# Layer 0 schedule: bias constants split in two and prepared later, bias matmul placed last in the shared down projection, table and first gathers after the shared expert, weight splitting spread over more parts

A Trainium2 kernel in raw Bass, reviewed for correctness before it was run.

## The reference

~~~python
import numpy as np
import jax
import jax.numpy as jnp
def _softmax(x, axis=-1):
    return jax.nn.softmax(x, axis=axis)
def _gelu(x):
    return jax.nn.gelu(x, approximate=True)
def _silu(x):
    return jax.nn.silu(x)
def _sigmoid(x):
    return jax.nn.sigmoid(x)
def _layernorm(x, axis=-1, eps=1e-05):
    m = jnp.mean(x, axis=axis, keepdims=True)
    v = jnp.var(x, axis=axis, keepdims=True)
    return (x - m) / jnp.sqrt(v + eps)
def _scatter_add(tgt, idx, src, axis=0):
    return tgt.at[idx].add(src)
def _segment_sum(src, seg, n):
    return jax.ops.segment_sum(src, seg, n)
kernel_name = 'mk_macaron_d1_jaxref_r8_86c20f'
def setup_inputs(seed: int=0):
    np.random.seed(seed)
    _w = jnp.asarray
    def _L0_attn_setup():
        import jax, jax.numpy as jnp
        import numpy as np
        H = 512
        D = H // 4
        key = jax.random.key(seed)
        k1, k2, k3, k4, k5 = jax.random.split(key, 5)
        x = jax.random.normal(k1, (4, 512, H), dtype=jnp.float32)
        s_in = 1.0 / np.sqrt(H)
        Wqkv = jax.random.normal(k2, (H, 3 * D), dtype=jnp.float32) * s_in
        bqkv = jax.random.normal(k3, (3 * D,), dtype=jnp.float32) * 0.01
        Wo = jax.random.normal(k4, (D, H), dtype=jnp.float32) * (1.0 / np.sqrt(D))
        bo = jax.random.normal(k5, (H,), dtype=jnp.float32) * 0.01
        return {'x': x, 'Wqkv': Wqkv, 'bqkv': bqkv, 'Wo': Wo, 'bo': bo}
    _L0_attn_in = _L0_attn_setup()
    def _L0_ffn_setup():
        import jax, jax.numpy as jnp
        import numpy as np
        DIM = 512
        INTER = 128
        E = 16
        GROUPS = 4
        LIM = 2
        K = 2
        SHARED_INTER = 2 * INTER
        SCALE = 1.0
        key = jax.random.key(seed)
        ks = jax.random.split(key, 16)
        def n(k, shape, s=0.02):
            return jax.random.normal(k, shape, jnp.float32) * s
        return {'x': jax.random.normal(ks[0], (1, 256, DIM), jnp.float32), 'router_w': n(ks[1], (DIM, E)), 'router_b': n(ks[2], (E,)), 'router_bias': n(ks[3], (E,), 1.0), 'ew1': n(ks[4], (E, DIM, INTER)), 'eb1': n(ks[5], (E, INTER)), 'ew2': n(ks[6], (E, DIM, INTER)), 'eb2': n(ks[7], (E, INTER)), 'ew3': n(ks[8], (E, INTER, DIM)), 'eb3': n(ks[9], (E, DIM)), 'sw1': n(ks[10], (DIM, SHARED_INTER)), 'sb1': n(ks[11], (SHARED_INTER,)), 'sw2': n(ks[12], (DIM, SHARED_INTER)), 'sb2': n(ks[13], (SHARED_INTER,)), 'sw3': n(ks[14], (SHARED_INTER, DIM)), 'sb3': n(ks[15], (DIM,))}
    _L0_ffn_in = _L0_ffn_setup()
    _d = {'L0_attn_x': _L0_attn_in['x'], 'L0_attn_Wqkv': _L0_attn_in['Wqkv'], 'L0_attn_bqkv': _L0_attn_in['bqkv'], 'L0_attn_Wo': _L0_attn_in['Wo'], 'L0_attn_bo': _L0_attn_in['bo'], 'L0_ffn_router_w': _L0_ffn_in['router_w'], 'L0_ffn_router_b': _L0_ffn_in['router_b'], 'L0_ffn_router_bias': _L0_ffn_in['router_bias'], 'L0_ffn_ew1': _L0_ffn_in['ew1'], 'L0_ffn_eb1': _L0_ffn_in['eb1'], 'L0_ffn_ew2': _L0_ffn_in['ew2'], 'L0_ffn_eb2': _L0_ffn_in['eb2'], 'L0_ffn_ew3': _L0_ffn_in['ew3'], 'L0_ffn_eb3': _L0_ffn_in['eb3'], 'L0_ffn_sw1': _L0_ffn_in['sw1'], 'L0_ffn_sb1': _L0_ffn_in['sb1'], 'L0_ffn_sw2': _L0_ffn_in['sw2'], 'L0_ffn_sb2': _L0_ffn_in['sb2'], 'L0_ffn_sw3': _L0_ffn_in['sw3'], 'L0_ffn_sb3': _L0_ffn_in['sb3']}
    _x0 = _d['L0_attn_x']
    _d['L0_attn_x'] = jax.random.normal(jax.random.fold_in(jax.random.key(seed), 1), (4, 512, 512), dtype=_x0.dtype)
    del _x0
    return _d
def reference(L0_attn_x, L0_attn_Wqkv, L0_attn_bqkv, L0_attn_Wo, L0_attn_bo, L0_ffn_router_w, L0_ffn_router_b, L0_ffn_router_bias, L0_ffn_ew1, L0_ffn_eb1, L0_ffn_ew2, L0_ffn_eb2, L0_ffn_ew3, L0_ffn_eb3, L0_ffn_sw1, L0_ffn_sb1, L0_ffn_sw2, L0_ffn_sb2, L0_ffn_sw3, L0_ffn_sb3):
    def _L0_attn_ref(x, Wqkv, bqkv, Wo, bo):
        import jax, jax.numpy as jnp
        import numpy as np
        H = 512
        D = H // 4
        B, S, C = x.shape
        d = C // 4
        qkv = jnp.einsum('bsc,cf->bsf', x, Wqkv) + bqkv
        qkv = qkv.reshape(B, S, 3, d)
        q, k, v = (qkv[:, :, 0], qkv[:, :, 1], qkv[:, :, 2])
        scale = 1.0 / jnp.sqrt(jnp.float32(d)).astype(x.dtype)
        attn = jnp.einsum('bqd,bkd->bqk', q, k) * scale
        attn = jax.nn.softmax(attn, axis=-1)
        out = jnp.einsum('bqk,bkd->bqd', attn, v)
        return jnp.einsum('bqd,dc->bqc', out, Wo) + bo
    def _L0_ffn_ref(x, router_w, router_b, router_bias, ew1, eb1, ew2, eb2, ew3, eb3, sw1, sb1, sw2, sb2, sw3, sb3):
        import jax, jax.numpy as jnp
        import numpy as np
        DIM = 512
        INTER = 128
        E = 16
        GROUPS = 4
        LIM = 2
        K = 2
        SHARED_INTER = 2 * INTER
        SCALE = 1.0
        shape = x.shape
        xt = x.reshape(-1, DIM)
        T = xt.shape[0]
        logits = xt @ router_w + router_b
        scores = jax.nn.softmax(logits.astype(jnp.float32), axis=-1) + router_bias
        g = scores.reshape(T, GROUPS, E // GROUPS)
        _, gidx = jax.lax.top_k(g.max(axis=-1), LIM)
        keep = jnp.zeros((T, GROUPS), bool).at[jnp.arange(T)[:, None], gidx].set(True)
        masked = jnp.where(keep[:, :, None], g, -jnp.inf).reshape(T, E)
        _, idx = jax.lax.top_k(masked, K)
        vals = (jnp.take_along_axis(scores, idx, axis=1) * SCALE).astype(x.dtype)
        gate = jnp.zeros((T, E), x.dtype).at[jnp.arange(T)[:, None], idx].add(vals)
        def step(y, p):
            w1, b1, w2, b2, w3, b3, ge = p
            h = jax.nn.silu(xt @ w1 + b1) * (xt @ w2 + b2)
            return (y + ge[:, None] * (h @ w3 + b3), None)
        y, _ = jax.lax.scan(step, jnp.zeros_like(xt), (ew1, eb1, ew2, eb2, ew3, eb3, gate.T))
        z = jax.nn.silu(xt @ sw1 + sb1) * (xt @ sw2 + sb2) @ sw3 + sb3
        return (y + z).reshape(shape)
    x = L0_attn_x
    x = x + 0.5 * _L0_ffn_ref(_layernorm(x, axis=-1), L0_ffn_router_w, L0_ffn_router_b, L0_ffn_router_bias, L0_ffn_ew1, L0_ffn_eb1, L0_ffn_ew2, L0_ffn_eb2, L0_ffn_ew3, L0_ffn_eb3, L0_ffn_sw1, L0_ffn_sb1, L0_ffn_sw2, L0_ffn_sb2, L0_ffn_sw3, L0_ffn_sb3)
    x = x + _L0_attn_ref(_layernorm(x, axis=-1), L0_attn_Wqkv, L0_attn_bqkv, L0_attn_Wo, L0_attn_bo)
    x = x + 0.5 * _L0_ffn_ref(_layernorm(x, axis=-1), L0_ffn_router_w, L0_ffn_router_b, L0_ffn_router_bias, L0_ffn_ew1, L0_ffn_eb1, L0_ffn_ew2, L0_ffn_eb2, L0_ffn_ew3, L0_ffn_eb3, L0_ffn_sw1, L0_ffn_sb1, L0_ffn_sw2, L0_ffn_sb2, L0_ffn_sw3, L0_ffn_sb3)
    return x
_drawn_inputs = setup_inputs
def setup_inputs(seed=0):
    import zlib
    import numpy as np
    out = dict(_drawn_inputs(seed))
    spreads = {}
    factors = {'L0_attn_bqkv': 5.206,
     'L0_attn_bo': 5.815,
     'L0_ffn_router_w': 8.0,
     'L0_ffn_router_b': 198.504,
     'L0_ffn_eb1': 8.0,
     'L0_ffn_eb2': 8.0,
     'L0_ffn_sb1': 33.4,
     'L0_ffn_sb2': 32.104}
    for name, (base, spread) in spreads.items():
        noise = np.random.default_rng([zlib.crc32(name.encode()), seed]).standard_normal(out[name].shape)
        drawn = base * np.exp(spread * noise) if base else spread * noise
        out[name] = jnp.asarray(drawn.astype(out[name].dtype))
    for name, factor in factors.items():
        out[name] = (out[name] * factor).astype(out[name].dtype)
    return out
~~~

## The kernel before

This version passed the check below.

Parts that the change does not touch are left out, as marked.

~~~python
import concourse.bass as bass
from concourse import mybir
from contextlib import ExitStack
P = 128
D = 512
KC = D // P
T = 2048
NT = T // P
G = 4
GT = NT // G
GW = GT * P
E = 16
EG = 4
TOPK = 2
FI = 128
SI = 256
SF = SI // P
HD = 128
EPS = 1e-5
SCALE = float(HD) ** -0.5
NB = (TOPK * T + E * (P - 1)) // P
NBP = NB + 1
RING = 4
WS = 32.0
LOW = -3.0e38
OUTSIDE = 1 << 20
C_ID, C_R, C_B = 0, 128, 256
C_REV16 = C_B + NBP
C_REV4 = C_REV16 + 16
C_THR = C_REV4 + 4
C_TK = C_THR + 16
C_P = C_TK + 32
C_EMOD = C_P + 1
C_MASK = C_EMOD + 1
# ... lines 35 to 37 left out
C_BQKV = C_SB2 + 2
C_RB = C_BQKV + 3
C_RBIAS = C_RB + 16
NKEEP = C_RBIAS + 16
S_TRI, S_SELS, S_SELV, S_B12, S_B3 = 0, 128, 256, 384, 640
NONCE = S_B3 + D
def macaron_kernel(nc, x_in, keep_in, once_in, rw_in, w12_in, w3_in, sw12_in, sw3_in, wqkv_in, wo_in, bo_in, out):
    F32, F16, BF16, I32, U32 = mybir.dt.float32, mybir.dt.float16, mybir.dt.bfloat16, mybir.dt.int32, mybir.dt.uint32
    ALU, ACT, AX = mybir.AluOpType, mybir.ActivationFunctionType, mybir.AxisListType
    with ExitStack() as ctx:
        def sb(name, shape, dt=F32):
            return ctx.enter_context(nc.sbuf_tensor(name, shape, dt))
        def sem(name):
            return ctx.enter_context(nc.semaphore(name))
        bank = [ctx.enter_context(nc.psum_tensor(f"bank{i}", [P, 512], F32)) for i in range(8)]
# ... lines 53 to 60 left out
        b12 = sb("b12", [P, 2 * FI], BF16)
        b3 = sb("b3", [P, D], BF16)
        tri = sb("tri", [P, P], BF16)
        ones = sb("ones", [P, P], BF16)
        sel_sb3 = sb("sel_sb3", [P, P], BF16)
        sel_bv = sb("sel_bv", [P, P], BF16)
        eoh = sb("eoh", [P, NBP], BF16)
        gates = sb("gates", [P, TOPK, NT])
        EIDS = 3
# ... lines 70 to 81 left out
        rinv = sb("rinv", [P, GT])
        s16 = sb("s16", [P, 16 * 6])
        xn = sb("xn", [P, 2, D])
        xT = sb("xT", [P, 3, KC, GW])
        shared = sb("shared", [P, 4 * 512])
        work = sb("work", [P, 5888])
        sh_h = shared[:, 0:1024].rearrange("p (f n) -> p f n", f=SF)
        sh_p = [shared[:, 1536:2048].bitcast(F16).rearrange("p (v n) -> p v n", v=2),
                shared[:, 0:512].bitcast(F16).rearrange("p (v n) -> p v n", v=2)]
        xTp = xT[:, :, :, :].rearrange("p s c n -> p (s c n)").bitcast(F16).rearrange("p (s c v n) -> p s c v n", s=3, c=KC, v=2)
        PIECE = 512
        flat = [w12[:, n * PIECE:(n + 1) * PIECE] for n in range(KC * E * 2 * FI // PIECE)]
        flat += [w3[:, n * PIECE:(n + 1) * PIECE] for n in range(E * D // PIECE)]
        NP = len(flat)
        CUTS = [0, 20, 40, NP]
        W12_FIRST = 16
        raw_at = flat[2:] + [xn[:, n, :] for n in range(2)]
        w12p = w12[:, :].bitcast(F16).rearrange("p (c m) -> p c m", c=KC)
        w3p = w3[:, :].bitcast(F16)
        raw_sw12 = w12[:, 0:KC * 2 * SI].rearrange("p (c n) -> p c n", c=KC)
        raw_sw3 = w12[:, 2048:2048 + SF * D].rearrange("p (f n) -> p f n", f=SF)
        raw_rw = w12[:, 3072:3072 + KC * E].rearrange("p (c n) -> p c n", c=KC)
        sh_u = shared[:, 1024:1536]
        wqkv = work[:, 0:1536].rearrange("p (c n) -> p c n", c=KC)
        wo = work[:, 1536:2048]
        qT, kT = work[:, 2048:2560], work[:, 2560:3072]
        v = work[:, 3072:3584].rearrange("p (t n) -> p t n", t=GT)
        prob = work[:, 3584:4608].rearrange("p (s n) -> p s n", s=2)
        pT = work[:, 4608:5632].rearrange("p (s t n) -> p s t n", s=2, t=GT)
        oT = work[:, 5632:5888].rearrange("p (s n) -> p s n", s=2)
        r32 = [work[:, 5632 + n * TOPK * NT:5632 + (n + 1) * TOPK * NT] for n in range(6)]
# ... lines 113 to 123 left out
        xn_slots = [xn[:, n, :] for n in range(2)] + [work[:, 2048 + n * D:2048 + (n + 1) * D] for n in range(5)]
        ident = keep[:, C_ID:C_ID + P]
        xn_d = [nc.dram_tensor(f"xn_d{l}", [T, D], F32) for l in range(2)]
        y_d = [nc.dram_tensor(f"y_d{l}", [TOPK * T, D], F32) for l in range(2)]
        keep_in_s, once_s, rw_s, x_s = sem("keep_loaded"), sem("once_loaded"), sem("rw_loaded"), [sem(f"x_loaded{g}") for g in range(G)]
        sw12_s, sw3_s, w12_s, w3_s = sem("sw12_loaded"), sem("sw3_loaded"), [sem(f"w12_loaded{n}") for n in range(2)], sem("w3_loaded")
        attw_s, bo_in_s = sem("attn_weights_loaded"), sem("attn_bias_loaded")
        bo_s = sem("attn_bias_added")
        consts_s = sem("consts_ready")
        sb2_s = sem("shared_bias_scaled")
        bn_s = sem("tile_stats_ready")
# ... lines 135 to 173 left out
        LN_ORDER = [("f0", 0), ("f0", 1), ("f0", 2), ("f0", 3), ("a", 0), ("a", 1), ("f1", 0), ("a", 2), ("f1", 1),
                    ("a", 3), ("f1", 2), ("f1", 3)]
        STAT_ORDER = [("f0", g) for g in range(G)] + [("a", 0), ("a", 1), ("a", 2), ("f1", 0), ("a", 3), ("f1", 1), ("f1", 2), ("f1", 3)]
        LN_AT = {(*key, i): GT * n + i for n, key in enumerate(LN_ORDER) for i in range(GT)}
# ... lines 178 to 188 left out
        TR_AT = {key: n for n, key in enumerate(fills)}
        lows = lambda n: sum(key[0] in ("f0", "f1") for key in fills[:n + 1])
        LN_TILE = {n: key for key, n in LN_AT.items()}
        XN_AT = [j % len(xn_slots) if j < NT else j % 2 for j in range(GT * len(LN_ORDER))]
# ... lines 193 to 196 left out
        XT_SLOT = {("f0", g): g % 3 for g in range(G)} | {("a", g): 2 for g in range(G)} | {("f1", g): g % 3 for g in range(G)}
        SPLITS = [(raw_rw, rw[:, :, 0, :], rw[:, :, 1, :])]
        SPLITS += [(raw_sw12[:, c, :], sw12[:, c, 0, :], sw12[:, c, 1, :]) for c in range(KC)]
        SPLITS += [(raw_sw3[:, f, :], sw3[:, f, 0, :], sw3[:, f, 1, :]) for f in range(SF)]
        SMALL = len(SPLITS)
# ... lines 202 to 219 left out
        SH = lambda l, g: l * G + g
# ... lines 221 to 226 left out
        YIN_AT = [0, 1, 2, 3, 6, 7, 4, 5] + [0, 1, 6, 7] * 2 + [t % len(yin) for t in range(NT)]
# ... lines 228 to 231 left out
        def _(sp):
# ... lines 233 to 246 left out
            sp.dma_start(raw_sw12, sw12_in).then_inc(sw12_s, 16)
            sp.dma_start(work[:, 0:NONCE], once_in).then_inc(once_s, 16)
            sp.dma_start(x[:, GT:2 * GT, :], xv[:, GT:2 * GT, :]).then_inc(x_s[1], 16)
            sp.dma_start(raw_sw3, sw3_in).then_inc(sw3_s, 16)
            sp.dma_start(bo[:, :], bo_in).then_inc(bo_in_s, 16)
            for g in range(2, G):
                sp.dma_start(x[:, g * GT:(g + 1) * GT, :], xv[:, g * GT:(g + 1) * GT, :]).then_inc(x_s[g], 16)
            sp.wait_ge(wlo_s, SMALL)
            n12, head = KC * E * 2 * FI, W12_FIRST * PIECE
            sp.dma_start(w12[:, 2 * PIECE:2 * PIECE + head], w12_in[:, 0:head]).then_inc(w12_s[0], 16)
            sp.wait_ge(trc_s, NT)
# ... lines 258 to 266 left out
            for l in range(2):
                for t in range(NT):
                    load_results(l, t)
        @block.gpsimd
        def _(pool):
            def rsqrt(n):
                pool.wait_ge(var_s, n + 1)
                pool.tensor_tensor(rstd[:, n, :], veps[:, n, :], mhalf[:, :], ALU.pow).then_inc(rstd_s, 1)
            def shared_part(l, g):
                u = SH(l, g)
                for f in range(SF):
                    pool.wait_ge(shact_s, u * 2 * SF + 2 * f + 2)
                    pool.tensor_tensor(sh_h[:, f, :], sh_h[:, f, :], sh_u, ALU.mult).then_inc(shmul_s, 1)
                    pool.wait_ge(shhi_s, u * SF + f + 1)
                    pool.tensor_tensor(sh_p[f][:, 1, :], sh_h[:, f, :], sh_p[f][:, 0, :], ALU.subtract).then_inc(shlo_s, 1)
                if g == G - 1:
                    first_gathers(l)
                for i in range(GT):
                    t = g * GT + i
                    pool.wait_ge(zc_s, u * GT + i + 1)
                    pool.tensor_tensor(x[:, t, :], x[:, t, :], sh_z[:, i % 2, :], ALU.add).then_inc(zadd_s, 1)
            last_token, last_result = pool.to_reg(T - 1), pool.to_reg(TOPK * T - 1)
            def gather(l, b, s):
                pool.tensor_copy(gi[:, s:s + 1], gidx[:, bass.ds(b, 1)]).then_inc(gi_s, 1)
                pool.wait_ge(gi_s, b + (l * NB + 1))
                pool.sem_inc(started_s)
                pool.indirect_dma_start(xg[:, s, :], None, xn_d[l][:, :], bass.IndirectOffsetOnAxis(ap=gi[:, s:s + 1], axis=0),
                                        bounds_check=last_token, oob_is_err=False).then_inc(got_s[s], 16)
            def scatter(l, b, s):
                pool.wait_ge(yo_s, l * NB + b + 1)
                pool.tensor_copy(si[:, s:s + 1], sidx[:, bass.ds(b, 1)]).then_inc(si_s, 1)
                pool.wait_ge(si_s, b + (l * NB + 1))
                pool.sem_inc(started_s)
                pool.indirect_dma_start(y_d[l][:, :], bass.IndirectOffsetOnAxis(ap=si[:, s:s + 1], axis=0), yo[:, s, :], None,
                                        bounds_check=last_result, oob_is_err=False).then_inc(put_s[s], 16)
            def first_gathers(l):
                pool.wait_ge(index_s, l + 1)
                for s in range(len(xn_slots)):
# ... lines 305 to 315 left out
                    if b + RING < NB:
                        pool.wait_ge(gT_s, l * NB + b + 1)
                        gather(l, b + RING, b % RING)
                    scatter(l, b, b % RING)
            def attn_bias(g):
                for i in range(GT):
                    t = g * GT + i
                    pool.wait_ge(xn_s, LN_AT["a", g, i] + 1)
                    pool.tensor_tensor(x[:, t, :], x[:, t, :], bo[:, :], ALU.add).then_inc(bo_s, 1)
            pool.memset(mhalf[:, :], -0.5).then_inc(mhalf_s, 1)
            pool.wait_ge(mhalf_s, 1)
            for n in range(G):
                rsqrt(n)
            for g in range(G):
                shared_part(0, g)
            experts(0)
            pool.wait_ge(bo_in_s, 16)
            rsqrt(STAT_ORDER.index(("a", 0)))
            rsqrt(STAT_ORDER.index(("a", 1)))
            for g in range(G):
                attn_bias(g)
                if g + 2 < G:
                    rsqrt(STAT_ORDER.index(("a", g + 2)))
                rsqrt(STAT_ORDER.index(("f1", g)))
            for g in range(G):
                shared_part(1, g)
            experts(1)
        @block.scalar
        def _(act):
            def copy_T(kind, g, i):
                k = TR_AT[kind, g, i]
                act.wait_ge(tr_s, k + 1)
                if kind == "p":
                    dst = pT[:, i % 2, :, :]
                else:
                    dst = xT[:, XT_SLOT[kind, g], :, i * P:(i + 1) * P]
                if kind in ("f0", "f1"):
                    dst = xTp[:, XT_SLOT[kind, g], :, 0, i * P:(i + 1) * P]
                if kind in ("f0", "f1"):
                    t = g * GT + i
                    slot = XN_AT[LN_AT[kind, g, i]]
                    act.dma_start(xn_d[int(kind[1])][t * P:(t + 1) * P, :], xn_slots[slot]).then_inc(xn_out[slot], 16)
                nc.scalar.activation(dst, bank[k % 2][:, :].rearrange("p (c n) -> p c n", c=KC), ACT.Copy).then_inc(trc_s, 1)
            def shared_part(l, g, beside_gate_up=(), beside_down=(), pieces=()):
                u = SH(l, g)
                spread = lambda q: [high_piece(SMALL + j) for j in list(pieces)[q * len(pieces) // 8:(q + 1) * len(pieces) // 8]]
                beside_down = list(beside_down)
                def high_part(f):
                    act.wait_ge(shmul_s, u * SF + f + 1)
                    nc.scalar.activation(sh_p[f][:, 0, :], sh_h[:, f, :], ACT.Copy).then_inc(shhi_s, 1)
                for m in range(2 * SF):
                    act.wait_ge(gu_s, u * 2 * SF + m + 1)
                    f = m // 2
                    if m % 2 == 0:
                        if u:
                            act.wait_ge(z_s, u * GT)
                        nc.scalar.activation(sh_h[:, f, :], bank[3][:, :], ACT.Silu, bias=keep[:, C_SB1 + f:C_SB1 + f + 1],
                                             scale=1.0 / WS).then_inc(shact_s, 1)
                    else:
                        if u or f:
                            act.wait_ge(shmul_s, u * SF + f)
                        nc.scalar.activation(sh_u, bank[4][:, :], ACT.Identity, bias=keep[:, C_SB2 + f:C_SB2 + f + 1]).then_inc(shact_s, 1)
                    for tile in share(beside_gate_up, m):
                        copy_T(*tile)
# ... lines 380 to 385 left out
                for i in range(GT):
                    n = u * GT + i
                    act.wait_ge(z_s, n + 1)
                    if n >= 2:
                        act.wait_ge(zadd_s, n - 1)
# ... lines 391 to 394 left out
            def attn_copies(g, n):
                act.wait_ge(qkv_s, 3 * g + n + 1)
                if n < 2:
                    nc.scalar.activation([qT, kT][n], bank[3 + n][:, :], ACT.Identity, bias=keep[:, C_BQKV + n:C_BQKV + n + 1]).then_inc(qkvc_s, 1)
                else:
                    nc.scalar.activation(v, bank[5][:, :].rearrange("p (t n) -> p t n", t=GT), ACT.Copy).then_inc(qkvc_s, 1)
# ... lines 401 to 432 left out
            def block_act(l, b, s):
                q = l * NB + b
                act.wait_ge(egu_s, q + 1)
                nc.scalar.activation(e_silu[:, s, :], bank[3 + s][:, 0:FI], ACT.Silu, scale=1.0 / WS).then_inc(esilu_s, 1)
            def block_copy_T(l, b, s):
                act.wait_ge(gT_s, b + (l * NB + 1))
# ... lines 439 to 446 left out
            def high_piece(j):
                weights_ready(act, j)
                if j >= SMALL + 2:
                    act.wait_ge(wlo_s, j - 1)
                nc.scalar.activation(SPLITS[j][1], SPLITS[j][0], ACT.Copy, scale=WS).then_inc(whi_s, 1)
            def high_parts(first, n):
                for j in range(first, first + n):
                    high_piece(j)
            act.dma_start(keep[:, :], keep_in).then_inc(keep_in_s, 16)
            act.wait_ge(keep_in_s, 16)
            for i in range(2):
                copy_T("f0", 0, i)
            high_parts(0, 1)
            for i in range(2, GT):
                copy_T("f0", 0, i)
            high_parts(1, SMALL - 1)
            act.wait_ge(sb2_s, 1)
            shared_part(0, 0, [("f0", g, i) for g in (1, 2) for i in range(GT)], [("f0", 3, i) for i in range(GT)])
            router_exp(0)
            for g in range(1, G):
                shared_part(0, g, pieces=range(CUTS[g - 1], CUTS[g]))
            experts(0)
            for i in range(GT):
                copy_T("a", 0, i)
            for g in range(G):
                attention(g)
            shared_part(1, 0, (), [("f1", 3, i) for i in range(GT)])
            router_exp(1)
            for g in range(1, G):
                shared_part(1, g)
            experts(1)
            for t in range(NT):
                act.wait_ge(comb_s, NT + t + 1)
                act.dma_start(out[t * P:(t + 1) * P, :], x[:, t, :]).then_inc(out_s, 16)
            act.wait_ge(out_s, 16 * NT)
        @block.tensor
        def _(pe):
            def bank_free(k):
                if k >= 2:
                    pe.wait_ge(trc_s, k - 1)
                    if lows(k - 2):
                        pe.wait_ge(trlo_s, lows(k - 2))
            def product(o, lhs, rhs, start, stop):
                for l_part, r_part in ((0, 0), (0, 1), (1, 0)):
                    ins = pe.matmul(o, lhs(l_part), rhs(r_part), start=start and l_part + r_part == 0, stop=stop and l_part == 1)
                return ins
            def fill_T(kind, g, i):
                k = TR_AT[kind, g, i]
# ... lines 495 to 518 left out
            def shared_part(l, g, beside_gate_up=(), beside_down=()):
# ... lines 520 to 523 left out
                if u == 0:
                    pe.wait_ge(wlo_s, 1 + KC)
                for m in range(2 * SF):
                    if u * 2 * SF + m >= 2:
                        pe.wait_ge(shact_s, u * 2 * SF + m - 1)
                    col = (m // 2) * P + (m % 2) * SI
                    for c in range(KC):
                        ins = product(bank[3 + m % 2][:, :], lambda v: sw12[:, c, v, col:col + P], lambda v: src[:, c, v, :],
                                      c == 0, c == KC - 1)
                    ins.then_inc(gu_s, 1)
                    for tile in share(beside_gate_up, m):
                        fill(*tile)
                def down(i, f):
                    n = u * GT + i
                    o = bank[5 + n % 3][:, :]
                    if f == 0:
                        if n >= 3:
                            pe.wait_ge(zc_s, n - 2)
                        if l and g == 0 and n % 3 == 2:
                            pe.wait_ge(att_s, NT)
                        pe.matmul(o, sel_sb3[:, :], b3[:, :], start=True, stop=False)
                    lhs, rhs = sh_p[f][:, :, i * P:(i + 1) * P], sw3[:, f, :, :]
                    pe.wait_ge(shhi_s, u * SF + f + 1)
                    pe.matmul(o, lhs[:, 0, :], rhs[:, 0, :], start=False, stop=False)
                    pe.matmul(o, lhs[:, 0, :], rhs[:, 1, :], start=False, stop=False)
                    pe.wait_ge(shlo_s, u * SF + f + 1)
                    ins = pe.matmul(o, lhs[:, 1, :], rhs[:, 0, :], start=False, stop=(f == SF - 1))
                    if f == SF - 1:
                        ins.then_inc(z_s, 1)
                        if beside_down:
                            fill(*beside_down.pop(0))
                if u == 0:
                    pe.wait_ge(wlo_s, SMALL)
                    pe.wait_ge(consts_s, 1)
                for i, f in ((0, 0), (1, 0), (2, 0), (0, 1), (1, 1), (2, 1), (3, 0), (3, 1)):
                    down(i, f)
                flush()
            def prefix(l):
                chosen = work[:, 4480:4608].bitcast(BF16)
                pe.wait_ge(chosen_s, l + 1)
                pe.wait_ge(trlo_s, NT * (l + 1))
                pe.matmul(bank[0][:, 0:NT * E], tri[:, :], chosen, start=True, stop=True)
                pe.matmul(bank[1][:, 0:NT * E], ones[:, :], chosen, start=True, stop=True).then_inc(prefix_s, 1)
            def table(l):
                ohr = work[:, 0:2048].bitcast(BF16)
                obv = work[:, 2048:2048 + 48 * 32].bitcast(BF16)
                pe.wait_ge(onehot_s, l + 1)
                for n in range(TOPK * NT):
                    ins = pe.matmul(bank[0][:, 0:2 * NBP], ohr[:, n * P:(n + 1) * P], obv[:, n * 2 * NBP:(n + 1) * 2 * NBP],
                                    start=(n == 0), stop=(n == TOPK * NT - 1))
                ins.then_inc(table_s, 1)
            def qkv(g, n):
# ... lines 576 to 580 left out
                if n < 2:
                    for c in range(KC):
                        ins = pe.matmul(bank[3 + n][:, :], wqkv[:, c, n * HD:(n + 1) * HD], src[:, c, :], start=(c == 0), stop=(c == KC - 1))
                    ins.then_inc(qkv_s, 1)
                    return
                if g:
                    pe.wait_ge(qkvc_s, 3 * g)
                for i in range(GT):
                    for c in range(KC):
                        ins = pe.matmul(bank[5][:, i * P:(i + 1) * P], src[:, c, i * P:(i + 1) * P], wqkv[:, c, 2 * HD:3 * HD],
                                        start=(c == 0), stop=False)
                    ins = pe.matmul(bank[5][:, i * P:(i + 1) * P], sel_bv[:, :], b12[:, 0:HD], start=False, stop=True)
                ins.then_inc(qkv_s, 1)
            def scores(g, i):
                if i == 0:
                    pe.wait_ge(qkvc_s, 3 * g + 2)
                if i >= 2:
                    pe.wait_ge(exp_s, g * GT + i - 1)
                pe.matmul(bank[3 + i % 2][:, :], qT[:, i * P:(i + 1) * P], kT, start=True, stop=True).then_inc(sc_s, 1)
            def probs_T(g, i):
                k = TR_AT["p", g, i]
# ... lines 602 to 615 left out
            def out_proj(g, i):
                n = g * GT + i
                pe.wait_ge(pvc_s, n + 1)
                if n:
                    pe.wait_ge(att_s, n)
                pe.matmul(bank[7][:, :], oT[:, i % 2, :], wo, start=True, stop=True).then_inc(o_s, 1)
            def attention(g):
                qkv(g, 0)
# ... lines 624 to 678 left out
            def block_down(l, b, s, e):
# ... lines 680 to 683 left out
                pe.matmul(o, eoh[:, bass.ds(b, 1)].to_broadcast([P, P]), b3[:, :], start=True, stop=False)
                product(o, lambda v: e_hT[:, s, v, :], lambda v: w3p[:, bass.ds(e * (2 * D) + v * D, D)], False, True).then_inc(ed_s, 1)
            def experts(l):
                pe.wait_ge(index_s, l + 1)
                if l == 0:
                    pe.wait_ge(wlo_s, SMALL + NP)
                block_T(l, 0, 0)
                def step(b, s, r, e, e_before):
                    block_gate_up(l, b, s, e)
                    if not (isinstance(b, int) and b == NB - 1):
                        block_T(l, b + 1, r)
                    if e_before is not None:
                        block_down(l, b - 1, 1 - s, e_before)
                    block_h_T(l, b, s)
# ... lines 698 to 700 left out
                pe.wait_ge(zc_s, NT * (l + 1))
                step(0, 0, 1, ids[0], None)
                for b in range(1, first):
                    step(b, b % 2, (b + 1) % RING, ids[b], ids[b - 1])
                with pe.Fori(0, (NB - 1) // turn) as n:
                    b = n * turn + first
                    ids = experts_of(b - 1, turn + 1)
                    for u in range(turn):
                        step(b + u, (first + u) % 2, (first + u + 1) % RING, ids[u + 1], ids[u])
                ids = experts_of(NB - 2, 2)
                step(NB - 1, 0, None, ids[1], ids[0])
                block_down(l, NB - 1, 0, ids[1])
            pe.wait_ge(keep_in_s, 16)
            for i in range(GT):
                fill("f0", 0, i)
            flush()
            shared_part(0, 0, [("f0", g, i) for g in (1, 2) for i in range(GT)], [("f0", 3, i) for i in range(GT)])
            shared_part(0, 1)
            prefix(0)
            shared_part(0, 2)
            table(0)
            shared_part(0, 3)
            experts(0)
            for i in range(GT):
                fill("a", 0, i)
            pe.wait_ge(attw_s, 32)
            for g in range(G):
                attention(g)
            shared_part(1, 0, (), [("f1", 3, i) for i in range(GT)])
            shared_part(1, 1)
            prefix(1)
            shared_part(1, 2)
            table(1)
            shared_part(1, 3)
            experts(1)
        @block.vector
        def _(ve):
            steps = [0]
            beside = []
            def settle(ins):
                steps[0] += 1
                ins.then_inc(vstep, 1)
                if beside and steps[0] % 3 < 2:
                    low_parts(beside.pop(0), 1)
                ve.wait_ge(vstep, steps[0])
            def kc(c, n):
                return keep[:, c:c + n]
            def combine(l, t):
                n = l * NT + t
                ve.wait_ge(yin_s[YIN_AT[n]], yin_count(n))
                y = yin[YIN_AT[n]]
                settle(ve.scalar_tensor_tensor(out=x[:, t, :], in0=y[:, 0, :], scalar=gates[:, 0, t:t + 1],
                                               in1=x[:, t, :], op0=ALU.mult, op1=ALU.add))
                ve.scalar_tensor_tensor(out=x[:, t, :], in0=y[:, 1, :], scalar=gates[:, 1, t:t + 1],
                                        in1=x[:, t, :], op0=ALU.mult, op1=ALU.add).then_inc(comb_s, 1)
            def low_part(kind, g, i):
                k = TR_AT[kind, g, i]
                ve.wait_ge(trc_s, k + 1)
                to = xTp[:, XT_SLOT[kind, g], :, :, i * P:(i + 1) * P]
                ve.tensor_tensor(to[:, :, 1, :], bank[k % 2][:, :].rearrange("p (c n) -> p c n", c=KC), to[:, :, 0, :],
                                 ALU.subtract).then_inc(trlo_s, 1)
            def low_parts(first, n):
                for j in range(first, first + n):
                    weights_ready(ve, j)
                    ve.wait_ge(whi_s, j + 1)
                    w, high, low = SPLITS[j]
                    ve.scalar_tensor_tensor(out=low, in0=w, scalar=WS, in1=high, op0=ALU.mult, op1=ALU.subtract).then_inc(wlo_s, 1)
            def tile_stats(kind, g, i):
                if kind == "f0":
# ... lines 770 to 775 left out
            def group_stats(kind, g):
# ... lines 777 to 780 left out
                settle(ins)
                ve.tensor_scalar(veps[:, n, :], mv[:, n, :, 1], EPS, None, ALU.add).then_inc(var_s, 1)
            def stats(kind, g):
                for i in range(GT):
                    tile_stats(kind, g, i)
                group_stats(kind, g)
            def normalize(kind, g, i):
# ... lines 788 to 794 left out
                ve.tensor_scalar(xn_slots[XN_AT[j]], x[:, g * GT + i, :], mv[:, n, i, 0:1], rstd[:, n, i:i + 1], ALU.subtract,
                                 ALU.mult).then_inc(xn_s, 1)
            def attention(g):
                def row_max(i):
                    ve.wait_ge(sc_s, g * GT + i + 1)
                    settle(ve.tensor_reduce(nmax[:, i:i + 1], bank[3 + i % 2][:, :], AX.X, ALU.max))
                    ve.tensor_scalar(nmax[:, i:i + 1], nmax[:, i:i + 1], -SCALE, None, ALU.mult).then_inc(nmax_s, 1)
                def add(i):
                    t = g * GT + i
# ... lines 804 to 807 left out
                    ve.scalar_tensor_tensor(out=x[:, t, :], in0=bank[7][:, :], scalar=rinv[:, i:i + 1], in1=x[:, t, :],
                                            op0=ALU.mult, op1=ALU.add).then_inc(att_s, 1)
                def combine_ahead(tiles):
                    if g + 2 < G:
# ... lines 812 to 855 left out
            NE = NT * E
            A = [work[:, n * NE:(n + 1) * NE] for n in range(8)]
            te = lambda a: a.rearrange("p (t e) -> p t e", e=E)
            S3 = [P, NT, E]
            def route_choose(l, pieces=()):
                lg, tmp, sc, ms = A[0], A[1], A[2], A[3]
                oh = [A[4], A[5]]
# ... lines 863 to 867 left out
                settle(ve.tensor_reduce(red, te(lg), AX.X, ALU.max))
                ve.tensor_tensor(te(lg), te(lg), red.unsqueeze(2).to_broadcast(S3), ALU.subtract).then_inc(lb_s, 1)
                ve.wait_ge(ex_s, l + 1)
                beside.extend(pieces)
# ... lines 872 to 897 left out
            def route_slots(l):
                oh = [A[4], A[5]]
                tot = [work[:, 6 * NE + n * 384:6 * NE + (n + 1) * 384].rearrange("p (t e) -> p t e", e=E) for n in range(2)]
                PAD = 8
# ... lines 902 to 939 left out
                NK = TOPK * NT
# ... lines 941 to 946 left out
                settle(ve.tensor_tensor(obv[:, :, 0, :], ob, kc(C_TK, NK).unsqueeze(2).to_broadcast(shb), ALU.mult))
                ve.tensor_scalar(obv[:, :, 1, :], ob, keep[:, C_P:C_P + 1], None, ALU.mult).then_inc(onehot_s, 1)
            def route_index(l):
                tk, pos, row, none = (work[:, 64 * n:64 * n + NBP] for n in range(4))
# ... lines 951 to 964 left out
            def block_h(l, b, s):
                ve.wait_ge(esilu_s, b + (l * NB + 1))
                ve.tensor_tensor(e_h[:, s, :], e_silu[:, s, :], bank[3 + s][:, FI:2 * FI], ALU.mult).then_inc(eh_s, 1)
            def block_hT(l, b, s):
                ve.wait_ge(ehT_s, b + (l * NB + 1))
                settle_step(ve.tensor_copy(e_hT[:, s, 0, :], bank[5][:, 0:P]), l, b)
                ve.tensor_tensor(e_hT[:, s, 1, :], bank[5][:, 0:P], e_hT[:, s, 0, :], ALU.subtract).then_inc(ehTc_s, 1)
            def settle_step(ins, l, b):
                ins.then_inc(ehhi_s, 1)
                ve.wait_ge(ehhi_s, b + (l * NB + 1))
            def block_low(l, b, s):
                ve.wait_ge(gTc_s, b + (l * NB + 1))
                ve.tensor_tensor(xgT[:, s, :, 1, :], bank[s][:, :].rearrange("p (c n) -> p c n", c=KC), xgT[:, s, :, 0, :],
                                 ALU.subtract).then_inc(glo_s, 1)
            def block_out(l, b, r):
                ve.wait_ge(ed_s, b + (l * NB + 1))
                if not (l == 0 and isinstance(b, int) and b < RING):
                    ve.wait_ge(put_s[r], ring_count(l, b, r))
                ve.tensor_copy(yo[:, r, :], bank[6 + r % 2][:, :]).then_inc(yo_s, 1)
            def experts(l):
                def step(b, r):
                    block_h(l, b, r % 2)
                    if not (isinstance(b, int) and b == NB - 1):
                        block_low(l, b + 1, (r + 1) % 2)
                    if not (isinstance(b, int) and b == 0):
                        block_out(l, b - 1, (r - 1) % RING)
                    block_hT(l, b, r % 2)
                first = 2 * RING - 2
                last = (NB - 1 - first) // RING * RING + first
                block_low(l, 0, 0)
                for b in range(first):
                    step(b, b % RING)
                with ve.Fori(0, (last - first) // RING) as n:
                    b = n * RING + first
                    for u in range(RING):
                        step(b + u, (first + u) % RING)
                for b in range(last, NB):
                    step(b, b % RING)
                block_out(l, NB - 1, (NB - 1) % RING)
            stats("f0", 0)
            for i in range(GT):
                normalize("f0", 0, i)
            low_part("f0", 0, 0)
            low_part("f0", 0, 1)
            low_parts(0, 1)
            low_part("f0", 0, 2)
            low_part("f0", 0, 3)
            ve.tensor_scalar(kc(C_SB2, SF), kc(C_SB2, SF), WS, None, ALU.mult).then_inc(sb2_s, 1)
            low_parts(1, KC)
            stats("f0", 1)
            for i in range(GT):
                normalize("f0", 1, i)
            stats("f0", 2)
            low_part("f0", 1, 0)
            low_part("f0", 1, 1)
            for i in range(GT):
                normalize("f0", 2, i)
            low_part("f0", 1, 2)
            low_part("f0", 1, 3)
            once = lambda c, n: work[:, c:c + n]
            ve.wait_ge(once_s, 16)
            ve.wait_ge(keep_in_s, 16)
            ve.tensor_copy(tri[:, :], once(S_TRI, P))
            ve.tensor_copy(sel_sb3[:, :], once(S_SELS, P))
            ve.tensor_copy(sel_bv[:, :], once(S_SELV, P))
            settle(ve.memset(ones[:, :], 1.0))
            raw = once(S_B12, 2 * FI + D)
            NR = 2 * FI + D
            hi = work[:, 4608:4608 + NR // 2].bitcast(BF16)
            mid = work[:, 5120:5120 + NR // 2].bitcast(BF16)
            acc = work[:, 1280:1280 + NR]
            settle(ve.tensor_copy(hi, raw))
            settle(ve.tensor_tensor(raw, raw, hi, ALU.subtract))
            settle(ve.tensor_copy(mid, raw))
            settle(ve.tensor_tensor(raw, raw, mid, ALU.subtract))
            for m, c in ((C_MASK, slice(0, 2 * FI)), (C_MASK3, slice(2 * FI, NR))):
                m = [keep[:, m + n:m + n + 1] for n in range(3)]
                settle(ve.tensor_scalar(acc[:, c], hi[:, c], m[0], None, ALU.mult))
                settle(ve.scalar_tensor_tensor(out=acc[:, c], in0=mid[:, c], scalar=m[1], in1=acc[:, c], op0=ALU.mult, op1=ALU.add))
                settle(ve.scalar_tensor_tensor(out=acc[:, c], in0=raw[:, c], scalar=m[2], in1=acc[:, c], op0=ALU.mult, op1=ALU.add))
            settle(ve.tensor_copy(b12[:, :], acc[:, 0:2 * FI]))
            ve.tensor_copy(b3[:, :], acc[:, 2 * FI:NR]).then_inc(consts_s, 1)
            low_parts(1 + KC, SF)
            stats("f0", 3)
            for i in range(GT):
                low_part("f0", 2, i)
            for i in range(GT):
                normalize("f0", 3, i)
            for i in range(GT):
                low_part("f0", 3, i)
            for s in range(2, len(xn_slots)):
                ve.wait_ge(xn_out[s], 16 * stores_from(s, range(NT)))
            route_choose(0, range(SMALL + CUTS[0], SMALL + CUTS[1]))
            assert not beside
            beside += range(SMALL + CUTS[1], SMALL + CUTS[2])
            route_slots(0)
            assert not beside
            route_index(0)
            low_parts(SMALL + CUTS[2], NP - CUTS[2])
            experts(0)
            for i in range(GT):
                combine(0, i)
                tile_stats("a", 0, i)
            group_stats("a", 0)
            for i in range(GT):
                normalize("a", 0, i)
# ... lines 1071 to 1076 left out
            for i in range(GT):
                normalize("f1", G - 1, i)
                if i:
                    low_part("f1", G - 1, i - 1)
            low_part("f1", G - 1, GT - 1)
            route_choose(1)
            route_slots(1)
# ... lines 1084 to 1087 left out
def kernel(**inputs):
# ... lines 1089 to 1142 left out
    ins = [nc.dram_tensor(k, v.shape, mybir.dt.from_np(v.dtype), kind="ExternalInput").ap() for k, v in arrays.items()]
    out = nc.dram_tensor("out", (T, D), mybir.dt.float32, kind="ExternalOutput").ap()
# ... lines 1145 to 1148 left out
~~~

## The change

The change lets the tensor engine start the first shared down projection before the bias constants are ready. The `sel_sb3`/`b3` matmul becomes the last of each accumulation group, and `b3` is prepared apart from `b12` by a helper, `bias_parts`. The vector engine first does the statistics, normalisation and low parts that other engines wait for, and leaves `tri`, `sel_bv`, `ones` and `b12` until later. In layer 0 the routing table and the first gathers move behind the last shared part, and the scalar engine's weight pieces are spread as 20, 10 and 10, with the last 8 afterwards.

~~~diff
--- before.py
+++ after.py
@@ -93,8 +93,9 @@
         flat = [w12[:, n * PIECE:(n + 1) * PIECE] for n in range(KC * E * 2 * FI // PIECE)]
         flat += [w3[:, n * PIECE:(n + 1) * PIECE] for n in range(E * D // PIECE)]
         NP = len(flat)
         CUTS = [0, 20, 40, NP]
+        PART_AT = [0, 20, 30, 40]
         W12_FIRST = 16
         raw_at = flat[2:] + [xn[:, n, :] for n in range(2)]
         w12p = w12[:, :].bitcast(F16).rearrange("p (c m) -> p c m", c=KC)
         w3p = w3[:, :].bitcast(F16)
@@ -278,9 +279,9 @@
                     pool.wait_ge(shact_s, u * 2 * SF + 2 * f + 2)
                     pool.tensor_tensor(sh_h[:, f, :], sh_h[:, f, :], sh_u, ALU.mult).then_inc(shmul_s, 1)
                     pool.wait_ge(shhi_s, u * SF + f + 1)
                     pool.tensor_tensor(sh_p[f][:, 1, :], sh_h[:, f, :], sh_p[f][:, 0, :], ALU.subtract).then_inc(shlo_s, 1)
-                if g == G - 1:
+                if l == 1 and g == G - 1:
                     first_gathers(l)
                 for i in range(GT):
                     t = g * GT + i
                     pool.wait_ge(zc_s, u * GT + i + 1)
@@ -327,8 +328,9 @@
             for n in range(G):
                 rsqrt(n)
             for g in range(G):
                 shared_part(0, g)
+            first_gathers(0)
             experts(0)
             pool.wait_ge(bo_in_s, 16)
             rsqrt(STAT_ORDER.index(("a", 0)))
             rsqrt(STAT_ORDER.index(("a", 1)))
@@ -463,9 +465,10 @@
             act.wait_ge(sb2_s, 1)
             shared_part(0, 0, [("f0", g, i) for g in (1, 2) for i in range(GT)], [("f0", 3, i) for i in range(GT)])
             router_exp(0)
             for g in range(1, G):
-                shared_part(0, g, pieces=range(CUTS[g - 1], CUTS[g]))
+                shared_part(0, g, pieces=range(PART_AT[g - 1], PART_AT[g]))
+            high_parts(SMALL + CUTS[2], NP - CUTS[2])
             experts(0)
             for i in range(GT):
                 copy_T("a", 0, i)
             for g in range(G):
@@ -540,22 +543,22 @@
                         if n >= 3:
                             pe.wait_ge(zc_s, n - 2)
                         if l and g == 0 and n % 3 == 2:
                             pe.wait_ge(att_s, NT)
-                        pe.matmul(o, sel_sb3[:, :], b3[:, :], start=True, stop=False)
                     lhs, rhs = sh_p[f][:, :, i * P:(i + 1) * P], sw3[:, f, :, :]
                     pe.wait_ge(shhi_s, u * SF + f + 1)
-                    pe.matmul(o, lhs[:, 0, :], rhs[:, 0, :], start=False, stop=False)
+                    pe.matmul(o, lhs[:, 0, :], rhs[:, 0, :], start=(f == 0), stop=False)
                     pe.matmul(o, lhs[:, 0, :], rhs[:, 1, :], start=False, stop=False)
                     pe.wait_ge(shlo_s, u * SF + f + 1)
-                    ins = pe.matmul(o, lhs[:, 1, :], rhs[:, 0, :], start=False, stop=(f == SF - 1))
+                    pe.matmul(o, lhs[:, 1, :], rhs[:, 0, :], start=False, stop=False)
                     if f == SF - 1:
-                        ins.then_inc(z_s, 1)
+                        if n == 0:
+                            pe.wait_ge(consts_s, 1)
+                        pe.matmul(o, sel_sb3[:, :], b3[:, :], start=False, stop=True).then_inc(z_s, 1)
                         if beside_down:
                             fill(*beside_down.pop(0))
                 if u == 0:
                     pe.wait_ge(wlo_s, SMALL)
-                    pe.wait_ge(consts_s, 1)
                 for i, f in ((0, 0), (1, 0), (2, 0), (0, 1), (1, 1), (2, 1), (3, 0), (3, 1)):
                     down(i, f)
                 flush()
             def prefix(l):
@@ -717,10 +720,10 @@
             shared_part(0, 0, [("f0", g, i) for g in (1, 2) for i in range(GT)], [("f0", 3, i) for i in range(GT)])
             shared_part(0, 1)
             prefix(0)
             shared_part(0, 2)
+            shared_part(0, 3)
             table(0)
-            shared_part(0, 3)
             experts(0)
             for i in range(GT):
                 fill("a", 0, i)
             pe.wait_ge(attw_s, 32)
@@ -1003,8 +1006,22 @@
                 block_out(l, NB - 1, (NB - 1) % RING)
             stats("f0", 0)
             for i in range(GT):
                 normalize("f0", 0, i)
+            once = lambda c, n: work[:, c:c + n]
+            def bias_parts(dst, col, n, mask):
+                raw = once(col, n)
+                hi, mid = (work[:, c:c + n // 2].bitcast(BF16) for c in (4608, 4864))
+                acc = work[:, 1280:1280 + n]
+                m = [keep[:, mask + k:mask + k + 1] for k in range(3)]
+                settle(ve.tensor_copy(hi, raw))
+                settle(ve.tensor_tensor(raw, raw, hi, ALU.subtract))
+                settle(ve.tensor_copy(mid, raw))
+                settle(ve.tensor_tensor(raw, raw, mid, ALU.subtract))
+                settle(ve.tensor_scalar(acc, hi, m[0], None, ALU.mult))
+                settle(ve.scalar_tensor_tensor(out=acc, in0=mid, scalar=m[1], in1=acc, op0=ALU.mult, op1=ALU.add))
+                settle(ve.scalar_tensor_tensor(out=acc, in0=raw, scalar=m[2], in1=acc, op0=ALU.mult, op1=ALU.add))
+                return ve.tensor_copy(dst, acc)
             low_part("f0", 0, 0)
             low_part("f0", 0, 1)
             low_parts(0, 1)
             low_part("f0", 0, 2)
@@ -1020,39 +1037,25 @@
             for i in range(GT):
                 normalize("f0", 2, i)
             low_part("f0", 1, 2)
             low_part("f0", 1, 3)
-            once = lambda c, n: work[:, c:c + n]
+            stats("f0", 3)
+            low_parts(1 + KC, SF)
+            low_part("f0", 2, 0)
+            low_part("f0", 2, 1)
+            low_part("f0", 2, 2)
+            low_part("f0", 2, 3)
+            for i in range(GT):
+                normalize("f0", 3, i)
             ve.wait_ge(once_s, 16)
-            ve.wait_ge(keep_in_s, 16)
+            ve.tensor_copy(sel_sb3[:, :], once(S_SELS, P))
+            bias_parts(b3[:, :], S_B3, D, C_MASK3).then_inc(consts_s, 1)
+            for i in range(GT):
+                low_part("f0", 3, i)
             ve.tensor_copy(tri[:, :], once(S_TRI, P))
-            ve.tensor_copy(sel_sb3[:, :], once(S_SELS, P))
             ve.tensor_copy(sel_bv[:, :], once(S_SELV, P))
-            settle(ve.memset(ones[:, :], 1.0))
-            raw = once(S_B12, 2 * FI + D)
-            NR = 2 * FI + D
-            hi = work[:, 4608:4608 + NR // 2].bitcast(BF16)
-            mid = work[:, 5120:5120 + NR // 2].bitcast(BF16)
-            acc = work[:, 1280:1280 + NR]
-            settle(ve.tensor_copy(hi, raw))
-            settle(ve.tensor_tensor(raw, raw, hi, ALU.subtract))
-            settle(ve.tensor_copy(mid, raw))
-            settle(ve.tensor_tensor(raw, raw, mid, ALU.subtract))
-            for m, c in ((C_MASK, slice(0, 2 * FI)), (C_MASK3, slice(2 * FI, NR))):
-                m = [keep[:, m + n:m + n + 1] for n in range(3)]
-                settle(ve.tensor_scalar(acc[:, c], hi[:, c], m[0], None, ALU.mult))
-                settle(ve.scalar_tensor_tensor(out=acc[:, c], in0=mid[:, c], scalar=m[1], in1=acc[:, c], op0=ALU.mult, op1=ALU.add))
-                settle(ve.scalar_tensor_tensor(out=acc[:, c], in0=raw[:, c], scalar=m[2], in1=acc[:, c], op0=ALU.mult, op1=ALU.add))
-            settle(ve.tensor_copy(b12[:, :], acc[:, 0:2 * FI]))
-            ve.tensor_copy(b3[:, :], acc[:, 2 * FI:NR]).then_inc(consts_s, 1)
-            low_parts(1 + KC, SF)
-            stats("f0", 3)
-            for i in range(GT):
-                low_part("f0", 2, i)
-            for i in range(GT):
-                normalize("f0", 3, i)
-            for i in range(GT):
-                low_part("f0", 3, i)
+            ve.memset(ones[:, :], 1.0)
+            settle(bias_parts(b12[:, :], S_B12, 2 * FI, C_MASK))
             for s in range(2, len(xn_slots)):
                 ve.wait_ge(xn_out[s], 16 * stores_from(s, range(NT)))
             route_choose(0, range(SMALL + CUTS[0], SMALL + CUTS[1]))
             assert not beside
~~~

## The check

The check is the build for the chip, then a run in the instruction-level simulator with its race detector on. The run must end, and the outputs must be finite and agree with the reference within bounds. The ways it can end:

A. it passes
B. a data race: two accesses to the same memory (SBUF, PSUM or DRAM) that nothing orders, a PSUM bank conflict among them
C. a semaphore race: a wait that different increments can meet, or an increment or clear that is not ordered with a wait and can change what the wait sees
D. deadlock or hang: instructions wait on each other for ever, whether the build finds the cycle, the simulator stops, or the run times out
E. NaN or inf turns up in an output or on the way
F. wrong values: finite, but they differ from the reference by more than the check allows
G. a read of memory that was never written or still holds another tile's data, or an access out of bounds
H. the build refuses the kernel: no space, an operand or instruction that the hardware rules do not allow, or a check of the builder such as low-precision accumulation
I. the chip stops the program with an error

## The review, before the run

**Down projection (PE).** The first product of a group now has `start=(f == 0)`, and the bias matmul closes it with `start=False, stop=True` and increments `z_s`. Tiles 0 to 2 use three different banks. Tile 3 returns to tile 0's bank behind `pe.wait_ge(zc_s, n - 2)`. The first bias matmul is `down(0, 1)` with n = 0, and it has `pe.wait_ge(consts_s, 1)`. `sel_sb3` is written before `b3` on the in-order vector queue. Safe.

**Deadlock on `consts_s`.** Before signalling it, the vector engine needs the copies of f0 groups 1 and 2 and the slots for `normalize("f0", 3, i)`. Tiles j = 12..15 reuse the slots of j = 5..8. All those fills and copies happen beside gate/up, before any `down`. Fill k = 10 needs `low_part("f0", 2, 0)`, which now comes earlier. No cycle.

**Weight pieces.** NP = 32 + 16 = 48. ACT issues 0–20, 20–30, 30–40, then 40–48, still in order. `route_slots(0)` may wait for pieces 30–39 from ACT part 3, and in part 3 piece j waits for low part j − 2, not for its own. Piece 42 needs low part 40, which follows `route_index`, hence `table(0)`, which PE reaches after part 3. No cycle.

**Gathers.** With `table(0)` after `shared_part(0, 3)`, the old place of `first_gathers(0)` would block the z additions. It moves after them, so this closes. Layer 1 keeps both old orders.

**Removed `keep_in_s` wait.** ACT waits for it before its first `copy_T`, and the vector engine has waited on `trc_s`. The `C_SB2` scaling already relied on this path. Safe.

**`tri`, `ones`, `sel_bv`, `b12`.** PE reads them only after `chosen_s`, behind the settled `b12` copy. Same-engine dependent steps in `bias_parts` are settled. `acc` at 1280 and the raw columns are clear of the xn slots at 2048–4608.

**Scratch `hi` and `mid` (least trusted).** They sit at `work[4608]` and `work[4864]`. The definition of `sh_z` is not shown, but its place can be inferred.
- It needs 2 × 512 fp32 words, 4 KiB per partition.
- The visible large tensors already take about 210.5 KB. The Trainium skill's SBUF page puts about 208 KiB (212,992 bytes) at a kernel's disposal, so a separate tensor does not fit.
- It cannot be in `shared`. The next part rewrites `sh_h` and `sh_u` without waiting for the last additions.
- `xn` and all three `xT` slots are live.
- In `work`, routing takes 0–2048 and beyond, xn slots take 2048–4608, and `r32` starts at 5632.

What remains is `work[:, 4608:5632]`, exactly 1024 words. The old scratch at 4608 and 5120 fits inside it, and was safe because every `down` waited for `consts_s`, signalled after all bias work.

The new `b3` pass is still safe, since no z exists before `consts_s`. The `b12` pass is not. It runs after `consts_s` and writes 4608–4736 and 4864–4992, both in `sh_z[:, 0, :]`.

Its only late wait is through `low_part("f0", 3, 3)`, on `trc_s` = 16. By then ACT has waited for `zadd_s` ≥ 2 (n = 3), which covers additions 0 and 1. Addition 2 reads `sh_z[:, 0, :]` on the pool engine, and nothing orders it before the vector write. Nor does anything make ACT's copy of z tile 4 into the same slot wait for the `b12` pass: it waits only for `z_s` ≥ 5 and `zadd_s` ≥ 3. In time the accesses may miss each other, so values may be right, but the order is missing and the race detector should report it.

Chances: A 20, B 66, C 2, D 5, E 1, F 3, G 2, H 1, I 0.

Forecast: B

## The result

The version failed with a data race.

~~~text
RaceCondition: Single-core race (core 0)
WRITE(work) without proper synchronization with prior op READ(work) which is Pool instruction #17, but this WRITE is only synchronized with Pool instructions through #16.
Prior Instruction I-163 :  PL TensorTensor wait:S[shared_out_copied]>=3 out=[dt.float32@x_set+1024:[[8192, 128], [1, 512]]] in=[dt.float32@x_set+1024:[[8192, 128], [1, 512]], dt.float32@work_set+4608:[[5888, 128], [1, 512]]] op=AluOpType.add  update:S[shared_added]++1
Current Instruction I-8519 : DVE TensorCopy out=[dt.bfloat16@work_set+9216:[[11776, 128], [1, 256]]] in=[dt.float32@work_set+384:[[5888, 128], [1, 256]]]  update:S[vector_step]++1
~~~

## The repair

A later version passed the same check. Against the failing version:

~~~diff
--- before.py
+++ after.py
@@ -1002,21 +1002,21 @@
                     for u in range(RING):
                         step(b + u, (first + u) % RING)
                 for b in range(last, NB):
                     step(b, b % RING)
                 block_out(l, NB - 1, (NB - 1) % RING)
             stats("f0", 0)
             for i in range(GT):
                 normalize("f0", 0, i)
             once = lambda c, n: work[:, c:c + n]
-            def bias_parts(dst, col, n, mask):
+            def bias_parts(dst, col, n, mask, scratch):
                 raw = once(col, n)
-                hi, mid = (work[:, c:c + n // 2].bitcast(BF16) for c in (4608, 4864))
+                hi, mid = (work[:, c:c + n // 2].bitcast(BF16) for c in scratch)
                 acc = work[:, 1280:1280 + n]
                 m = [keep[:, mask + k:mask + k + 1] for k in range(3)]
                 settle(ve.tensor_copy(hi, raw))
                 settle(ve.tensor_tensor(raw, raw, hi, ALU.subtract))
                 settle(ve.tensor_copy(mid, raw))
                 settle(ve.tensor_tensor(raw, raw, mid, ALU.subtract))
                 settle(ve.tensor_scalar(acc, hi, m[0], None, ALU.mult))
                 settle(ve.scalar_tensor_tensor(out=acc, in0=mid, scalar=m[1], in1=acc, op0=ALU.mult, op1=ALU.add))
                 settle(ve.scalar_tensor_tensor(out=acc, in0=raw, scalar=m[2], in1=acc, op0=ALU.mult, op1=ALU.add))
@@ -1042,25 +1042,25 @@
             low_parts(1 + KC, SF)
             low_part("f0", 2, 0)
             low_part("f0", 2, 1)
             low_part("f0", 2, 2)
             low_part("f0", 2, 3)
             for i in range(GT):
                 normalize("f0", 3, i)
             ve.wait_ge(once_s, 16)
             ve.tensor_copy(sel_sb3[:, :], once(S_SELS, P))
-            bias_parts(b3[:, :], S_B3, D, C_MASK3).then_inc(consts_s, 1)
+            bias_parts(b3[:, :], S_B3, D, C_MASK3, (1792, 4608)).then_inc(consts_s, 1)
             for i in range(GT):
                 low_part("f0", 3, i)
             ve.tensor_copy(tri[:, :], once(S_TRI, P))
             ve.tensor_copy(sel_bv[:, :], once(S_SELV, P))
             ve.memset(ones[:, :], 1.0)
-            settle(bias_parts(b12[:, :], S_B12, 2 * FI, C_MASK))
+            settle(bias_parts(b12[:, :], S_B12, 2 * FI, C_MASK, (1792, 1920)))
             for s in range(2, len(xn_slots)):
                 ve.wait_ge(xn_out[s], 16 * stores_from(s, range(NT)))
             route_choose(0, range(SMALL + CUTS[0], SMALL + CUTS[1]))
             assert not beside
             beside += range(SMALL + CUTS[1], SMALL + CUTS[2])
             route_slots(0)
             assert not beside
             route_index(0)
             low_parts(SMALL + CUTS[2], NP - CUTS[2])
~~~

## Why

The fault is the scratch memory of the `b12` pass: `hi, mid = (work[:, c:c + n // 2].bitcast(BF16) for c in (4608, 4864))`, run by `settle(bias_parts(b12[:, :], S_B12, 2 * FI, C_MASK))`. When it runs, those words can still hold shared-expert output that has not yet been added to `x`.

The message identifies both sides.
- The vector write goes to bf16 offset 9216, which is fp32 word 4608. It covers 256 elements and reads from word 384. `S_B12` is 384 and `2 * FI` is 256, so this is `ve.tensor_copy(hi, raw)` of the `b12` pass.
- The pool read is the addition `pool.tensor_tensor(x[:, t, :], x[:, t, :], sh_z[:, i % 2, :], ALU.add)`. Offset 1024 in `x` is 2 × 512, so the tile is 2. The wait for 3 equals `u * GT + i + 1` with u = 0 and i = 2.
- Its input starts at word 4608 of `work`, so `sh_z[:, 0, :]` is 4608 to 5119. `hi` (4608–4735) and `mid` (4864–4991) both lie inside it.

The missing order can be counted.
- Before the `b12` pass, the vector engine's last visible wait on progress elsewhere is `ve.wait_ge(trc_s, k + 1)` in `low_part("f0", 3, 3)`.
- The scalar engine makes that copy beside the down projection of the first shared part. There it waits `act.wait_ge(zadd_s, n - 1)`, which for n = 3 means two additions.
- The vector engine is therefore ordered after the additions of tiles 0 and 1 and not after that of tile 2. This fits "only synchronized with Pool instructions through #16" against instruction #17.

Before the change the same region was safe. All bias work ended in one `consts_s` increment, and `pe.wait_ge(consts_s, 1)` stood ahead of every `down`. No output tile could exist while the scratch was in use. The change signals `consts_s` after `b3` alone and prepares `b12` later, but kept the scratch in the same region.

The cure is the `scratch` argument, together with `(1792, 1920)` in the `b12` call. Each of its parts takes 128 words, so `hi` is 1792–1919 and `mid` 1920–2047. They end where the `xn` slots in `work` begin, at 2048. They also lie above `acc` (1280–1535) and the loaded constants, which end at `NONCE` = 1152. The two accesses no longer share a byte, so no order is needed. This removes the fault rather than hiding it from the detector.

The new pair for `b3`, `(1792, 4608)`, does not remove the reported race. The `b3` pass still writes 4608, and may. The first `z_s` increment comes from a matmul behind `pe.wait_ge(consts_s, 1)`, and `consts_s` follows the `b3` pass.

The repair leaves the bias matmul's position, `PART_AT`, and the moved `table(0)` and `first_gathers(0)` as they were, and the later version passed with them. They are not at fault.

Not settled: whether values would have come out wrong, since the run stopped at the race. No run reported the mirror hazard that the review also raised, in which the scalar engine copies tile 4's output into the same slot while `b12` scratch is live. The code points against it. The scalar engine runs `router_exp(0)` before `shared_part(0, 1)`, and that step works on what `route_choose(0)` signals with `lb_s`, which the vector engine reaches after the settled `b12` pass. The body of `router_exp` is left out, so its wait on `lb_s` is inferred.

## On a chip

It could do harm on a chip: the Trainium skill's "Trainium Architecture — The Big Picture" says the engines run in parallel and that unsynchronised access to the same memory is a real hazard. If the vector write came first, tile 2 of `x` would receive bf16 scratch bits in columns 0–127, and in columns 256–383 from `mid`. The code shows that nothing prevents this, but no timing shown says how often it would happen.

## The review in hindsight

The forecast B was right, and the review named the very pair of accesses in the message. Two steps decided it.

The first was to locate `sh_z`, whose definition is left out, by ruling out a separate tensor, `shared`, `xn` and `xT`, and then the used ranges of `work`. The result, "`work[:, 4608:5632]`, exactly 1024 words", agrees with the tool's `work_set+4608` for the slot of an even tile.

The second was to treat the two bias passes separately. The review cleared the `b3` pass because no z exists before `consts_s`. It then counted for the `b12` pass: "By then ACT has waited for `zadd_s` ≥ 2 (n = 3), which covers additions 0 and 1. Addition 2 reads `sh_z[:, 0, :]` on the pool engine, and nothing orders it before the vector write." That is the message's gap of one pool instruction.

Its further claim, that nothing makes the scalar engine's copy of tile 4 wait for the `b12` pass, looked at that copy's own waits and overlooked `router_exp(0)`, which comes earlier in the scalar engine's order. The forecast did not need that claim.

The parts it cleared, namely the order of weight pieces, the gathers, the `consts_s` cycle and the removed `keep_in_s` wait, stayed in the version that passed.

## What to carry to other kernels

When preparation work moves past the signal that used to end it, check its scratch memory as well as its results. A region may have been free only because every user waited for that signal. For each half of a split job, list what lives at its scratch addresses at the new time. Then count how far its last wait reaches into the other engine's reads; covering all but one is still a race.
